# A change to a kernel

A Trainium2 kernel in raw Bass. Each change is traced through the code before it is run; then its result is given, and at the end why.

## The inputs

The reference program's inputs, by name, type and shape:

~~~text
x: float32 [32, 64, 512]
ctx_4096: float32 [32, 64, 512]
g_xattn: float32 [2]
g_ffn: float32 [2]
L0_xattn_Wq: float32 [64, 64]
L0_xattn_bq: float32 [64]
L0_xattn_Wk: float32 [64, 64]
L0_xattn_bk: float32 [64]
L0_xattn_Wv: float32 [64, 64]
L0_xattn_bv: float32 [64]
L0_xattn_Wo: float32 [64, 64]
L0_xattn_bo: float32 [64]
L0_ffn_gate_w: float32 [16, 512]
L0_ffn_w_gate_up: float32 [16, 256, 512]
L0_ffn_w_down: float32 [16, 512, 128]
L0_ffn_shared_w_gate_up: float32 [1024, 512]
L0_ffn_shared_w_down: float32 [512, 512]
L1_xattn_Wq: float32 [64, 64]
L1_xattn_bq: float32 [64]
L1_xattn_Wk: float32 [64, 64]
L1_xattn_bk: float32 [64]
L1_xattn_Wv: float32 [64, 64]
L1_xattn_bv: float32 [64]
L1_xattn_Wo: float32 [64, 64]
L1_xattn_bo: float32 [64]
L1_ffn_qweight: int32 [8, 512, 16]
L1_ffn_lut4: float32 [512, 16]
L1_ffn_lut8: float32 [512, 256]
L1_ffn_bias: float32 [512]
~~~

## The kernel

This version passes the check below. Parts that the changes do not touch are left out, as marked.

~~~python
from contextlib import ExitStack
import concourse.bass as bass
from concourse import mybir
P = 128
B, C, T = 32, 64, 512
TILES = B * C // P
TC = T // P
HEADS0, WINDOW = 8, 16
HD = C // HEADS0
GROUPS = 2 * HEADS0
LEFT = WINDOW // 2
PADDED = T + WINDOW - 1
HEADS1 = 8
LH = T // HEADS1
EXPERTS, EI, SI = 16, 128, 512
SLOT_TILES = 2 * B * C // P + EXPERTS - 1
SLOTS = SLOT_TILES * P
UNROLL = 4
TURNS = (SLOT_TILES + UNROLL - 1) // UNROLL
LAST_TILES = SLOT_TILES - UNROLL * (TURNS - 1)
OF_BUFFER = (SLOT_TILES + 1) // 2, SLOT_TILES // 2
PICK_TURN = 2
WL_BANKS = 0, 1, 6, 7
CODES = 16
EPS = 1e-5
WORK = 10750
ALU = mybir.AluOpType
ACT = mybir.ActivationFunctionType
AX = mybir.AxisListType
F32, F16, I32, U32 = mybir.dt.float32, mybir.dt.float16, mybir.dt.int32, mybir.dt.uint32
CT = 64
CHUNKS = T // CT
STEPS, ROUNDS = 8, 4
QK_STEPS = ((0, 0, 2, 0), (0, 2, 2, 2), (1, 0, 2, 4), (1, 2, 2, 6), (2, 0, 4, 8), (0, 0, 4, 12))
QK_OF_GROUP = 2, 4, 5, 6
SBANK, RBANK, PB_BANKS = 4, 6, 6
AV_SLOTS = (1, 0), (1, 1), (2, 0), (2, 1), (0, 0), (0, 1), (1, 0), (1, 1)
GW = 4
SLOT = GW * T
PAIRED = 6
A_LINKS = 3
R_LINKS = 4
LATE_EXPERTS = 4
def later(i, first=1):
    return not (isinstance(i, int) and i < first)
def follows(i, n):
    return not (isinstance(i, int) and i + n >= TILES)
def build(nc, a):
    ctx = ExitStack()
    with ctx:
        def sb(name, shape, dt=F32):
            return ctx.enter_context(nc.sbuf_tensor(name, shape, dt))
        def sem(name):
            return ctx.enter_context(nc.semaphore(name))
        X = sb("X", [P, TILES, T])
        w_att = sb("w_att", [P, 8, P])
        bias_att = sb("bias_att", [P, 8])
        ident = sb("ident", [P, P])
        gates = sb("gates", [P, 4])
# ... lines 60 to 66 left out
        ctx_t = sb("ctx_t", [P, T])
        xn = sb("xn", [P, T])
        xo = sb("xo", [P, T])
        counts = xo[:, 0:(TILES + 1) * EXPERTS].rearrange("p (i e) -> p i e", e=EXPERTS)
# ... lines 71 to 78 left out
        ps = ctx.enter_context(nc.psum_tensor("ps", [P, 8, 512], F32))
        used = {}
        def carve(area, key, n):
            at = used.get(key, 0)
            used[key] = at + n
            assert used[key] <= area.shape[1], (key, used[key])
            return area[:, at:at + n]
# ... lines 86 to 92 left out
        k_pad = w1(PADDED + 1)
# ... lines 94 to 113 left out
        zr = [w1l(SLOT) for _ in range(3)]
# ... lines 115 to 153 left out
        picked = w2s(4 * T).rearrange("p (o i) -> p o i", o=4)
        to_tile = [t[:, 0:TILES * SLOT_TILES // 2].bitcast(F16).rearrange("p (c s) -> p c s", s=SLOT_TILES) for t in (xn, ctx_t)]
        bits = picked.rearrange("p o i -> p (o i)").bitcast(I32).rearrange("p (b m n) -> p b m n", b=4, n=8)
        w3 = lambda n: carve(w_exp.rearrange("p e n -> p (e n)"), 3, n)
# ... lines 158 to 168 left out
        xfT = w3(T)
        obuf = w3(T)
        m3 = w3(8)
        s3 = w3(8)
        r3 = w3(8)
        bqk = w3(2 * P).rearrange("p (a o) -> p a o", a=2)
        bias_ffn = w3(T)
        x2_rows = nc.dram_tensor("x2_rows", [B * C, T], F32, kind="Internal").ap()
        y_slots = nc.dram_tensor("y_slots", [SLOTS, T], F32, kind="Internal").ap()
        y_rows = y_slots.rearrange("(r s) d -> r s d", s=SLOT_TILES)
        x_rows = a["x"].rearrange("b c t -> (b c) t")
        c_rows = a["ctx"].rearrange("b c t -> (b c) t")
        o_rows = a["out"].rearrange("b c t -> (b c) t")
        S = {}
        for name in """zeroed small_loaded layer1_loaded shared_loaded iota_done ident_done gates_done gbias_done x_loaded ctx_loaded
                experts_loaded stats_ready veps_ready rstd_ready a_normed b_normed normed
                late_loaded
                heads_done heads_turned spread_ready q_projected k_projected v_projected q_copied k_copied v_copied
                qk_done d_done diff_read exp_done p_ready bc_done av_read pairs_added w_done r_read xo2_ready x1_done
                x1_ready a_link x2_stored x2_turned x2T_ready logits_done logits_read r_link routed gated g_done u_done
                tanh_done act_ready act_turned actT_ready down_done xffn_ready ffn_added
                c_link tri_ready counted ranked slots_ready e1_done to_row_ready d_to_tile_ready p_to_tile_ready
                ids_summed ids_ready tables_loaded
                experts_known picked_ready added
                y_col wl_turned wlT_ready const3_loaded gated_bias bias_added q3_done k3_done xn_ready
                qk3_ready v_done v3_copied prT_ready halves_ready half_mixed top_ready s3_done d_link d3_ready e3_done p3_ready pT_done av_done
                xh_ready wo3_done xo3_ready xo3_added xf_turned xfT_ready y3_done out_ready out_stored""".split():
            S[name] = sem(name)
        for u in range(UNROLL):
            S[f"gathered{u}"] = sem(f"gathered{u}")
        for b in range(2):
            for name in "turned xT_ready gu_done th2_done act2_ready act2_turned act2T_ready dn_done ysb_ready y_stored".split():
                S[f"{name}{b}"] = sem(f"{name}{b}")
        for u in range(4):
            for k in range(2):
                S[f"rows{u}{k}_gathered"] = sem(f"rows{u}{k}_gathered")
        s = type("Sems", (), S)
        def S_(name):
            return S[name]
        def windows(t, start, n, step, width):
            return bass.AP(t.tensor, t.offset + start, [list(t.ap[0]), [step, n], [1, width]])
        def chunk_windows(t, start):
            return bass.AP(t.tensor, t.offset + start, [list(t.ap[0]), [CT, 4], [1, GW], [1, CT]])
        def spread_bank(m, c):
            return (2 + 4 * m + c) % PB_BANKS
        def half_slot(n):
            slot, h = AV_SLOTS[n]
            return zr[slot][:, h * (SLOT // 2):(h + 1) * (SLOT // 2)]
        def token_of(h):
            return token[:, h * 8:(h + 1) * 8].unsqueeze(2).unsqueeze(3).broadcast_to([P, TILES // 2, 2, SLOT_TILES])
        N_FIRST = 2 + 2 + 1
        N_LAYER1 = 2
        block = ctx.enter_context(nc.Block())
        @block.sync
        def _(sp):
            def load(dst, src, sm=s.small_loaded):
                sp.dma_start(dst, src).then_inc(sm, 16)
# ... lines 226 to 231 left out
            def load_x(i):
                sp.wait_ge(s.x_loaded, 16 * i)
                sp.dma_start(X[:, bass.ds(i, 1), :], x_rows[bass.ds(i * P, P), :]).then_inc(s.x_loaded, 16)
            def load_ctx(i):
                sp.wait_ge(s.v_projected, i)
                sp.dma_start(ctx_t[:, :], c_rows[bass.ds(i * P, P), :]).then_inc(s.ctx_loaded, 16)
            def load_expert(e, done=s.experts_loaded):
                sp.dma_start(w_exp[:, bass.ds(e, 1), 0:TC * 2 * EI], a["w_gu"][bass.ds(e * P, P), :]).then_inc(done, 16)
                sp.dma_start(w_exp[:, bass.ds(e, 1), TC * 2 * EI:], a["w_dn"][bass.ds(e * P, P), :]).then_inc(done, 16)
            def store_x2(i):
                sp.wait_ge(s.b_normed, i + 1)
                sp.dma_start(x2_rows[bass.ds(i * P, P), :], x2).then_inc(s.x2_stored, 16)
            def turn(i, before=True, expert=True):
                if follows(i, 1):
                    load_ctx(i + 1)
                if expert:
                    load_expert(i)
                if follows(i, 2):
                    load_x(i + 2)
                if before:
                    store_x2(i - 1)
# ... lines 253 to 267 left out
            store_x2(last)
            sp.wait_ge(s.w_done, STEPS * TILES)
            load(lut, a["lut4"], s.tables_loaded)
            load(words, a["words"], s.tables_loaded)
# ... lines 272 to 275 left out
            def store_y(it, u):
                b = u % 2
                sp.wait_ge(S_(f"ysb_ready{b}"), 2 * it + u // 2 + 1)
                sp.dma_start(y_rows[:, bass.ds(UNROLL * it + u, 1), :], ysb[b]).then_inc(S_(f"y_stored{b}"), 16)
# ... lines 280 to 290 left out
            def out_tile(i):
                sp.wait_ge(s.out_ready, i + 1)
                sp.dma_start(o_rows[bass.ds(i * P, P), :], obuf).then_inc(s.out_stored, 16)
            def next_ctx(i):
                sp.wait_ge(s.v_done, i)
                sp.dma_start(ctx_t[:, :], c_rows[bass.ds(i * P, P), :]).then_inc(s.ctx_loaded, 16)
# ... lines 297 to 308 left out
        def _(pool):
            pool.memset(w_att[:, :, :], 0.0).then_inc(s.zeroed, 1)
            pool.memset(consts[:, 0:1], -0.5).then_inc(s.iota_done, 1)
            pool.memset(k_pad, 0.0).then_inc(s.iota_done, 1)
            pool.memset(v_pad, 0.0).then_inc(s.iota_done, 1)
            pool.iota(iota16, pattern=[[1, EXPERTS]], base=0, channel_multiplier=0,
# ... lines 315 to 331 left out
            def root():
                pool.wait_ge(s.stats_ready, 1)
                pool.sem_clear(s.stats_ready)
                pool.tensor_scalar(veps[:, :], mv[:, 1:2], EPS, None, ALU.add).then_inc(s.veps_ready, 1)
                pool.wait_ge(s.veps_ready, 1)
                pool.sem_clear(s.veps_ready)
                pool.tensor_tensor(rstd[:, :], veps[:, :], consts[:, 0:1], ALU.pow).then_inc(s.rstd_ready, 1)
            def add_pairs():
                for n in range(PAIRED):
                    z = half_slot(n)
                    pool.wait_ge(s.av_read, n + 1)
                    pool.tensor_tensor(z[:, 0:SLOT // 4], z[:, 0:SLOT // 4], z[:, SLOT // 4:SLOT // 2],
                                       ALU.add).then_inc(s.pairs_added, 1)
            def add_ffn(i):
                pool.wait_ge(s.xffn_ready, i + 1)
                pool.tensor_tensor(X[:, bass.ds(i, 1), :], X[:, bass.ds(i, 1), :], xffn.unsqueeze(1),
                                   ALU.add).then_inc(s.ffn_added, 1)
            def count(i):
                pool.wait_ge(s.routed, i + 1)
                pool.wait_ge(s.counted, 2 * i + 1)
                pool.tensor_tensor(counts[:, bass.ds(i + 1, 1), :], counts[:, bass.ds(i, 1), :],
                                   onehot[:, bass.ds(i, 1), 0, :], ALU.add).then_inc(s.counted, 1)
                pool.wait_ge(s.r_link, R_LINKS * (i + 1))
                pool.wait_ge(s.counted, 2 * i + 2)
                pool.tensor_tensor(counts[:, bass.ds(i + 1, 1), :], counts[:, bass.ds(i + 1, 1), :],
                                   onehot[:, bass.ds(i, 1), 1, :], ALU.add).then_inc(s.counted, 1)
            def turn(i, before2=True, before=True, after=True):
                if before:
                    root()
                if after:
                    root()
                add_pairs()
                if before2:
                    add_ffn(i - 2)
                if before:
                    count(i - 1)
            root()
            turn(0, before2=False, before=False)
            turn(1, before2=False)
            with pool.Fori(2, TILES - 1) as i:
                turn(i)
            turn(TILES - 1, after=False)
            pool.wait_ge(s.w_done, STEPS * TILES)
            pool.memset(ones, 1.0).then_inc(s.tri_ready, 1)
            pool.memset(tri, 1.0).then_inc(s.tri_ready, 1)
            pool.iota(token, pattern=[[P, TILES]], base=0, channel_multiplier=1,
                      allow_small_or_imprecise_dtypes=True).then_inc(s.tri_ready, 1)
            pool.iota(slot_no, pattern=[[1, SLOT_TILES]], base=0, channel_multiplier=0,
                      allow_small_or_imprecise_dtypes=True).then_inc(s.tri_ready, 1)
            pool.iota(row_no, pattern=[[1, P]], base=0, channel_multiplier=0,
                      allow_small_or_imprecise_dtypes=True).then_inc(s.tri_ready, 1)
            pool.iota(codes, pattern=[[1, CODES]], base=0, channel_multiplier=0,
                      allow_small_or_imprecise_dtypes=True).then_inc(s.tri_ready, 1)
            pool.memset(low_bits.bitcast(mybir.dt.uint8), 1).then_inc(s.tri_ready, 1)
            pool.wait_ge(s.tri_ready, 7)
# ... lines 387 to 389 left out
            root()
            add_ffn(TILES - 2)
            pool.wait_ge(s.p_to_tile_ready, 1)
            pool.tensor_tensor(to_tile[1].rearrange("p (i k) s -> p i k s", k=2), to_tile[1].rearrange("p (i k) s -> p i k s", k=2),
                               token_of(1), ALU.mult).then_inc(s.p_to_tile_ready, 1)
            pool.wait_ge(s.ids_ready, 1)
            pool.wait_ge(s.x2_stored, 16 * TILES)
            pool.wait_ge(s.u_done, TILES)
            def gather_slots(t):
                n, u = divmod(t, UNROLL)
                if n:
                    pool.wait_ge(S_(f"gathered{u}"), 16 * n)
                    pool.wait_ge(S_(f"turned{u % 2}"), 2 * (n - 1) + u // 2 + 1)
                pool.indirect_dma_start(out=xg[u], out_offset=None, in_=x2_rows,
                                        in_offset=bass.IndirectOffsetOnAxis(ap=ids[:, t:t + 1], axis=0)
                                        ).then_inc(S_(f"gathered{u}"), 16)
# ... lines 406 to 413 left out
            def gather(i):
                n, u = divmod(i, 4)
                for k in range(2):
                    if n:
                        pool.wait_ge(S_(f"rows{u}{k}_gathered"), 16 * n)
                    pool.indirect_dma_start(out=yg[:, i, k, :], out_offset=None, in_=y_slots,
                                            in_offset=bass.IndirectOffsetOnAxis(ap=slot_of[:, i, k:k + 1], axis=0)
                                            ).then_inc(S_(f"rows{u}{k}_gathered"), 16)
            def add_bias(i):
                pool.wait_ge(s.normed, i + 1)
                pool.tensor_tensor(X[:, bass.ds(i, 1), :], X[:, bass.ds(i, 1), :], bias_ffn.unsqueeze(1),
                                   ALU.add).then_inc(s.bias_added, 1)
            def turn3(i):
                if follows(i, 2):
# ... lines 428 to 439 left out
            pool.wait_ge(s.gated_bias, 1)
            for i in range(TILES):
                turn3(i)
            root()
            add_bias(TILES - 1)
        @block.scalar
        def _(act_e):
            sc = act_e
            sc.dma_start(gates[:, 0:4], a["gate4"].partition_broadcast(P)).then_inc(s.small_loaded, 16)
            for h in range(2):
                sc.dma_start(bias_att[h * C:(h + 1) * C, :], a["b_att"]).then_inc(s.small_loaded, 16)
            sc.wait_ge(s.small_loaded, 16 * N_FIRST)
            sc.activation(gates[:, :], gates[:, :], ACT.Tanh).then_inc(s.gates_done, 1)
            def turned(i):
                sc.wait_ge(s.x2_turned, i + 1)
                sc.activation(x2T, ps[:, 2, :], ACT.Copy).then_inc(s.x2T_ready, 1)
            def copy_q(i):
                sc.wait_ge(s.q_projected, i + 1)
                sc.activation(q, ps[:, RBANK, :], ACT.Identity, bias=bias_att[:, 0:1]).then_inc(s.q_copied, 1)
            def copy_k(i):
                sc.wait_ge(s.k_projected, i + 1)
                if later(i):
                    sc.wait_ge(s.d_done, 4 * i)
                sc.activation(k_pad[:, LEFT:LEFT + T], ps[:, RBANK + 1, :], ACT.Identity, bias=bias_att[:, 1:2]).then_inc(s.k_copied, 1)
            def copy_v(i):
                sc.wait_ge(s.v_projected, i + 1)
                if later(i):
                    sc.wait_ge(s.w_done, STEPS * i)
                sc.activation(v_pad[:, LEFT:LEFT + T], ps[:, 3, :], ACT.Identity, bias=bias_att[:, 2:3]).then_inc(s.v_copied, 1)
            def gate_swapped(i):
                sc.wait_ge(s.w_done, STEPS * (i + 1))
                if later(i):
                    sc.wait_ge(s.x1_done, i)
                for h in range(2):
                    rows, other = slice(h * C, (h + 1) * C), slice((1 - h) * C, (2 - h) * C)
                    sc.activation(xo2[other], ps[rows, RBANK + 1, :], ACT.Identity, bias=gbias[rows, 0:1],
                                  scale=gates[rows, 0:1]).then_inc(s.xo2_ready, 1)
            def gate(i):
                sc.wait_ge(s.g_done, i + 1)
                if later(i):
                    sc.wait_ge(s.act_ready, i)
                sc.activation(th, ps[:, 0, :], ACT.Tanh, scale=0.5).then_inc(s.tanh_done, 1)
            def exps(i):
                sc.wait_ge(s.diff_read, i + 1)
                sc.activation(ps[:, SBANK:SBANK + 2, :], ps[:, SBANK:SBANK + 2, :], ACT.Exp, scale=HD ** -0.5).then_inc(s.exp_done, 1)
            def gate_ffn(i):
                sc.wait_ge(s.down_done, i + 1)
                if later(i):
                    sc.wait_ge(s.ffn_added, i)
                sc.activation(xffn, ps[:, 0, :], ACT.Copy, scale=gates[:, 2:3]).then_inc(s.xffn_ready, 1)
            def turn(i, before2=True, before=True, after=True):
                if before:
                    gate_swapped(i - 1)
                copy_v(i)
                if before2:
                    gate_ffn(i - 2)
                if before:
                    turned(i - 1)
                exps(i)
                if before:
                    gate(i - 1)
                if after:
                    copy_k(i + 1)
                    copy_q(i + 1)
# ... lines 504 to 522 left out
            def copy_xT(it, u):
                b, k = u % 2, 2 * it + u // 2
                sc.wait_ge(S_(f"turned{b}"), k + 1)
                sc.activation(xT[b], ps[:, b, :], ACT.Copy).then_inc(S_(f"xT_ready{b}"), 1)
            def copy_act2(it, u):
                b, k = u % 2, 2 * it + u // 2
                sc.wait_ge(S_(f"act2_turned{b}"), k + 1)
                sc.activation(act2T[b], ps[:, 2 + b, 0:EI], ACT.Copy).then_inc(S_(f"act2T_ready{b}"), 1)
            def copy_y(it, u):
                b, k = u % 2, 2 * it + u // 2
                sc.wait_ge(S_(f"dn_done{b}"), k + 1)
                if later(it) or u >= 2:
                    sc.wait_ge(S_(f"y_stored{b}"), 16 * k)
                sc.activation(ysb[b], ps[:, 4 + u, :], ACT.Copy).then_inc(S_(f"ysb_ready{b}"), 1)
# ... lines 537 to 557 left out
            def copy_v(i):
                sc.wait_ge(s.v_done, i + 1)
                sc.activation(vv[0], ps[:, 4, :], ACT.Identity, bias=bias_att[:, 6:7]).then_inc(s.v3_copied, 1)
                for h in range(2):
                    rows, other = slice(h * C, (h + 1) * C), slice((1 - h) * C, (2 - h) * C)
                    sc.activation(vv[1][other], ps[rows, 4, :], ACT.Identity,
                                  bias=bias_att[rows, 6:7]).then_inc(s.v3_copied, 1)
            def copy_xf(i):
                sc.wait_ge(s.xf_turned, i + 1)
                sc.activation(xfT, ps[:, 5, :], ACT.Copy).then_inc(s.xfT_ready, 1)
# ... lines 568 to 597 left out
        def _(dve):
            def part_statistics(src):
                dve.bn_stats(stats[:, :], src).then_inc(s.halves_ready, 1)
            def aggregate():
                dve.wait_ge(s.halves_ready, 1)
                dve.sem_clear(s.halves_ready)
                dve.bn_aggr(mv[:, :], stats[:, :]).then_inc(s.stats_ready, 1)
            def statistics(src):
                part_statistics(src)
                aggregate()
            def root_in():
                dve.wait_ge(s.rstd_ready, 1)
                dve.sem_clear(s.rstd_ready)
            def normalise(src, out, done):
                dve.tensor_scalar(out, src, mv[:, 0:1], rstd[:, :], ALU.subtract, ALU.mult).then_inc(done, 1)
            def row_tile(i):
                return X[:, bass.ds(i, 1), :].squeeze(1)
            sv = ps[:, SBANK:SBANK + 2, :].rearrange("p b (w t) -> p (b w) t", t=CT)
            dv = diff.rearrange("p (w t) -> p w t", t=CT)
            def per_window(t):
                return t.unsqueeze(1).broadcast_to([P, WINDOW, CT])
            def qk(i, n):
                slot, at, nw, w = QK_STEPS[n]
                if n == 0:
                    dve.wait_ge(s.q_copied, i + 1)
                    dve.wait_ge(s.k_copied, i + 1)
                if n == 0 and later(i):
                    dve.wait_ge(s.w_done, STEPS * i - 2)
                if n == 2 and later(i):
                    dve.wait_ge(s.w_done, STEPS * i)
                if n == 5:
                    dve.wait_ge(s.d_done, 4 * i + 1)
                dve.tensor_tensor(zr[slot][:, at * T:(at + nw) * T].rearrange("p (w t) -> p w t", w=nw),
                                  q.unsqueeze(1).broadcast_to([P, nw, T]), windows(k_pad, w, nw, 1, T),
                                  ALU.mult).then_inc(s.qk_done, 1)
            def scores_max(i):
                dve.wait_ge(s.d_done, 4 * (i + 1))
                dve.tensor_reduce(smax, sv.rearrange("p w t -> p t w"), AX.X, ALU.max).then_inc(s.a_link, 1)
                dve.wait_ge(s.a_link, A_LINKS * i + 1)
                dve.tensor_tensor(sv, sv, per_window(smax), ALU.subtract).then_inc(s.diff_read, 1)
            def sum_exps(i):
                dve.wait_ge(s.exp_done, i + 1)
                dve.tensor_reduce(ssum, sv.rearrange("p w t -> p t w"), AX.X, ALU.add).then_inc(s.a_link, 1)
            def invert_sums(i):
                dve.wait_ge(s.a_link, A_LINKS * i + 2)
                dve.reciprocal(srec, ssum).then_inc(s.a_link, 1)
            def normalise_exps(i):
                dve.wait_ge(s.a_link, A_LINKS * (i + 1))
                dve.tensor_tensor(dv, sv, per_window(srec), ALU.mult).then_inc(s.p_ready, 1)
            def av(i, n):
                m, par = divmod(n, 2)
                if n == 0:
                    dve.wait_ge(s.v_copied, i + 1)
                if n >= 6:
                    dve.wait_ge(s.w_done, STEPS * i + n - 5)
                bank = spread_bank(m, 2 * par)
                dve.wait_ge(s.bc_done, ROUNDS * i + m + 1)
                dve.tensor_tensor(half_slot(n).rearrange("p (w c t) -> p c w t", w=GW, c=4),
                                  ps[:, bank:bank + 2, :].rearrange("p b (h w t) -> p (b h) w t", h=2, w=GW),
                                  chunk_windows(v_pad, 4 * CT * par + GW * m), ALU.mult).then_inc(s.av_read, 1)
            def residual(i):
                dve.wait_ge(s.w_done, STEPS * (i + 1))
                dve.scalar_tensor_tensor(X[:, bass.ds(i, 1), :], ps[:, RBANK:RBANK + 1, :], gates[:, 0:1], X[:, bass.ds(i, 1), :],
                                         ALU.mult, ALU.add).then_inc(s.r_read, 1)
                dve.wait_ge(s.r_read, i + 1)
                dve.wait_ge(s.xo2_ready, 2 * (i + 1))
                dve.tensor_tensor(X[:, bass.ds(i, 1), :], X[:, bass.ds(i, 1), :], xo2.unsqueeze(1),
                                  ALU.add).then_inc(s.x1_ready, 1)
                dve.wait_ge(s.x1_ready, 1)
                dve.sem_clear(s.x1_ready)
                statistics(row_tile(i))
            def finish_residual(i):
                root_in()
                dve.sem_inc(s.x1_done, 1)
                if later(i):
                    dve.wait_ge(s.x2_stored, 16 * i)
                    dve.wait_ge(s.x2_turned, i)
                normalise(row_tile(i), x2, s.b_normed)
            def start(i):
                dve.wait_ge(s.x_loaded, 16 * (i + 1))
                dve.tensor_copy(held[:, :], consts[:, 0:1])
                part_statistics(row_tile(i))
            def finish_start(i):
                root_in()
                if later(i):
                    dve.wait_ge(s.q_projected, i)
                normalise(row_tile(i), xn[:, :], s.a_normed)
            def copy_logits(i):
                dve.wait_ge(s.logits_done, i + 1)
                dve.tensor_copy(lg, ps[:, 3, 0:EXPERTS]).then_inc(s.logits_read, 1)
            def top_logits(i):
                dve.wait_ge(s.logits_read, i + 1)
                dve.tensor_copy(held[:, :], lg[:, 0:1])
                dve.max(top, lg).then_inc(s.top_ready, 1)
            def top_experts(i):
                dve.wait_ge(s.top_ready, 1)
                dve.sem_clear(s.top_ready)
                dve.max_index(topi, top, lg).then_inc(s.r_link, 1)
                dve.tensor_tensor(margin[:, bass.ds(i, 1)], top[:, 1:2], top[:, 0:1], ALU.subtract).then_inc(s.r_link, 1)
            def expert_numbers(i):
                dve.wait_ge(s.r_link, R_LINKS * i + 2)
                dve.tensor_copy(topf, topi[:, 0:2]).then_inc(s.r_link, 1)
            def mark_experts(i):
                dve.wait_ge(s.r_link, R_LINKS * i + 3)
                for k in range(2):
                    dve.tensor_scalar(onehot[:, bass.ds(i, 1), k, :].squeeze(1), iota16, topf[:, k:k + 1], None,
                                      ALU.is_equal).then_inc(s.r_link if k else s.routed, 1)
            def gate_in(i):
                dve.wait_ge(s.tanh_done, i + 1)
                dve.scalar_tensor_tensor(th, th, 1.0, ps[:, 0, :], ALU.add, ALU.mult).then_inc(s.gated, 1)
            def up_in(i):
                dve.wait_ge(s.gated, i + 1)
                dve.wait_ge(s.u_done, i + 1)
                if later(i):
                    dve.wait_ge(s.down_done, i)
                dve.scalar_tensor_tensor(actT, th, 0.5, ps[:, 1, :], ALU.mult, ALU.mult).then_inc(s.act_ready, 1)
            dve.wait_ge(s.iota_done, 4)
            def turn(i, before=True, after=True):
                qk(i, 0)
                qk(i, 1)
                if before:
                    residual(i - 1)
                qk(i, 2)
                qk(i, 3)
                if before:
                    finish_residual(i - 1)
                for n in range(4, len(QK_STEPS)):
                    qk(i, n)
                if after:
                    start(i + 1)
                    aggregate()
                scores_max(i)
                if after:
                    finish_start(i + 1)
                if before:
                    copy_logits(i - 1)
                    top_logits(i - 1)
                sum_exps(i)
                if before:
                    gate_in(i - 1)
                invert_sums(i)
                normalise_exps(i)
                if before:
                    up_in(i - 1)
                    top_experts(i - 1)
                    expert_numbers(i - 1)
                    mark_experts(i - 1)
                for n in range(STEPS):
                    av(i, n)
# ... lines 747 to 750 left out
            for n in range(2):
                dve.tensor_tensor(gbias[:, n:n + 1], bias_att[:, 4 * n + 3:4 * n + 4], gates[:, n:n + 1],
                                  ALU.mult).then_inc(s.gbias_done, 1)
            turn(0, before=False)
            with dve.Fori(1, TILES - 1) as i:
# ... lines 756 to 762 left out
            def link(ins):
                links[0] += 1
                ins.then_inc(s.c_link, 1)
                dve.wait_ge(s.c_link, links[0])
# ... lines 767 to 796 left out
            dve.scalar_tensor_tensor(slot_of[:, :, :].rearrange("p i k -> p (i k)"), rowf, float(SLOT_TILES), base,
                                     ALU.mult, ALU.add).then_inc(s.slots_ready, 1)
            def rows_of(g):
                c = slice(8 * g, 8 * (g + 1))
                dve.tensor_tensor(to_row[:, c, :], row_no.unsqueeze(1).broadcast_to([P, 8, P]),
                                  rowf[:, c].unsqueeze(2).broadcast_to([P, 8, P]), ALU.is_equal).then_inc(s.to_row_ready, 1)
            rows_of(0)
            for h in range(2):
# ... lines 805 to 808 left out
            dve.tensor_tensor(to_tile[0].rearrange("p (i k) s -> p i k s", k=2), to_tile[0].rearrange("p (i k) s -> p i k s", k=2),
                              token_of(0), ALU.mult).then_inc(s.d_to_tile_ready, 1)
            for g in range(1, 4):
                rows_of(g)
# ... lines 813 to 816 left out
            for at in range(0, SLOT_TILES, 32):
# ... lines 818 to 821 left out
                link(dve.tensor_reduce(exp_of[0:1, at:at + n], am, AX.X, ALU.add))
            dve.tensor_scalar(exp_id[0:1, 1:1 + SLOT_TILES], exp_of[0:1, :], -1.0, None, ALU.add).then_inc(s.experts_known, 1)
            dve.wait_ge(s.down_done, TILES)
            dve.wait_ge(s.ffn_added, TILES)
            def gate_expert(it, u):
                b, k = u % 2, 2 * it + u // 2
                dve.wait_ge(S_(f"th2_done{b}"), k + 1)
                dve.scalar_tensor_tensor(th2[b], th2[b], 1.0, ps[:, 2 + b, 0:EI], ALU.add, ALU.mult).then_inc(S_(f"act2_ready{b}"), 1)
                dve.wait_ge(S_(f"act2_ready{b}"), 2 * k + 1)
                dve.scalar_tensor_tensor(act2[b], th2[b], 0.5, ps[:, 2 + b, EI:2 * EI], ALU.mult, ALU.mult).then_inc(S_(f"act2_ready{b}"), 1)
            def take_bits(shifts):
                for sh in shifts:
                    ins = dve.scalar_tensor_tensor(bits[:, :, :, sh].rearrange("p b m -> p (b m)"), words.rearrange("p b o w -> p (b o w)"), sh,
                                                   low_bits.broadcast_to([P, 4 * 4 * 16]),
                                                   ALU.logical_shift_right, ALU.bitwise_and)
                return ins
            def join_bits(b):
                link(dve.scalar_tensor_tensor(bits[:, 0], bits[:, b], b, bits[:, 0],
                                              ALU.logical_shift_left, ALU.bitwise_or))
# ... lines 841 to 863 left out
            def pick(c):
                dve.wait_ge(s.added, c + 1)
                dve.scalar_tensor_tensor(picked, code, codes[:, bass.ds(c, 1)],
                                         lut[:, :, bass.ds(c, 1)].broadcast_to([P, 4, T]),
                                         ALU.is_equal, ALU.mult).then_inc(s.picked_ready, 1)
            def add_picked(c):
                dve.wait_ge(s.picked_ready, c + 1)
                dve.tensor_tensor(wl, wl, picked, ALU.add).then_inc(s.added, 1)
            with dve.Fori(PICK_TURN, PICK_TURN + CODES // 2) as it:
                for u in range(UNROLL):
# ... lines 874 to 878 left out
            dve.wait_ge(s.const3_loaded, 16 * 5)
            dve.tensor_scalar(bias_ffn, bias_ffn, gates[:, 3:4], None, ALU.mult).then_inc(s.gated_bias, 1)
            def mix(i, n, u):
                for k in range(2):
# ... lines 883 to 886 left out
                    dve.scalar_tensor_tensor(X[:, bass.ds(i, 1), :], yg[:, bass.ds(i, 1), k, :], comb[:, k, bass.ds(i, 1)],
                                             X[:, bass.ds(i, 1), :], ALU.mult, ALU.add).then_inc(s.half_mixed, 1)
                dve.wait_ge(s.half_mixed, 1)
                dve.sem_clear(s.half_mixed)
                statistics(row_tile(i))
            def finish_mix(i):
                root_in()
                if later(i):
                    dve.wait_ge(s.q3_done, i)
                normalise(row_tile(i), xn[:, :], s.xn_ready)
            def copy_qk(i, m):
                dve.wait_ge((s.q3_done, s.k3_done)[m], i + 1)
                dve.tensor_tensor((qT, kT)[m].rearrange("p (j o) -> p j o", j=TC),
                                  ps[:, 2 + m, :].rearrange("p (j o) -> p j o", j=TC),
                                  bqk[:, m, :].unsqueeze(1).broadcast_to([P, TC, P]), ALU.add).then_inc(s.qk3_ready, 1)
            s3v = ps[:, 0:2, 0:4 * C].rearrange("p f (j e) -> p f j e", e=C)
            d3v = pr.rearrange("p (j f e) -> p f j e", f=2, e=C)
            def per_head(t):
                return t.rearrange("p (f j) -> p f j", f=2).unsqueeze(3).broadcast_to([P, 2, 4, C])
            def finish(i):
                dve.wait_ge(s.bias_added, i + 1)
                dve.wait_ge(s.y3_done, i + 1)
                if later(i):
                    dve.wait_ge(s.out_stored, 16 * i)
                dve.scalar_tensor_tensor(obuf.unsqueeze(1), ps[:, 7:8, :], gates[:, 3:4], X[:, bass.ds(i, 1), :],
                                         ALU.mult, ALU.add).then_inc(s.out_ready, 1)
            def residual3(i):
                dve.wait_ge(s.xo3_ready, i + 1)
                dve.tensor_tensor(X[:, bass.ds(i, 1), :], X[:, bass.ds(i, 1), :], xo[:, :].unsqueeze(1),
                                  ALU.add).then_inc(s.x1_ready, 1)
                dve.wait_ge(s.x1_ready, 1)
                dve.sem_clear(s.x1_ready)
                dve.sem_inc(s.xo3_added, 1)
                statistics(row_tile(i))
            def finish_residual3(i):
                root_in()
                if later(i):
                    dve.wait_ge(s.xf_turned, i)
                normalise(row_tile(i), xf, s.normed)
            def turn3(i, n, u):
# ... lines 927 to 932 left out
                dve.wait_ge(s.e3_done, i + 1)
                dve.tensor_reduce(s3, d3v, AX.X, ALU.add).then_inc(s.d_link, 1)
                dve.wait_ge(s.d_link, 3 * i + 2)
                dve.reciprocal(r3, s3).then_inc(s.d_link, 1)
                dve.wait_ge(s.d_link, 3 * i + 3)
                dve.tensor_tensor(d3v, d3v, per_head(r3), ALU.mult).then_inc(s.p3_ready, 1)
                if follows(i, 2):
                    finish_mix(i + 2)
# ... lines 941 to 958 left out
                for u in range(4):
                    turn3(4 * n + 2 + u, n + 1, u)
            for i in range(TILES - 2, TILES):
                turn3(i, 0, 0)
            residual3(TILES - 1)
            finish(TILES - 2)
            finish_residual3(TILES - 1)
            finish(TILES - 1)
        @block.tensor
        def _(pe):
            def mm(out, lhsT, rhs, start=True, stop=True, **kw):
                return pe.matmul(out, lhsT, rhs, start=start, stop=stop, **kw)
            def turn4(out, src, done):
                for j in range(4):
                    ins = pe.transpose(out[:, j * P:(j + 1) * P], src[:, j * P:(j + 1) * P], ident[:, :])
                ins.then_inc(done, 1)
            def project_q(i):
                pe.wait_ge(s.a_normed, i + 1)
                if later(i, 2):
                    pe.wait_ge(s.r_read, i - 1)
                mm(ps[:, RBANK, :], w_att[:, 0, :], xn[:, :]).then_inc(s.q_projected, 1)
            def project_k(i):
                pe.wait_ge(s.ctx_loaded, 16 * (i + 1))
                if later(i, 2):
                    pe.wait_ge(s.xo2_ready, 2 * (i - 1))
                mm(ps[:, RBANK + 1, :], w_att[:, 1, :], ctx_t[:, :]).then_inc(s.k_projected, 1)
            def project_v(i):
                mm(ps[:, 3, :], w_att[:, 2, :], ctx_t[:, :]).then_inc(s.v_projected, 1)
            def scores(i, g):
                pe.wait_ge(s.qk_done, QK_OF_GROUP[g])
                if g == 3:
                    pe.sem_clear(s.qk_done)
                slot = zr[g % 3].rearrange("p (w t) -> p w t", w=GW)
                for f in range(2):
                    for c in range(4):
                        at = (2 * c + f) * CT
                        ins = mm(ps[32 * c:32 * (c + 1), SBANK + g // 2, g % 2 * GW * CT:(g % 2 + 1) * GW * CT],
                                 heads[:, f, 0, :], slot[:, :, at:at + CT], f == 0, f == 1)
                ins.then_inc(s.d_done, 1)
            def spread_round(m):
                for f in range(2):
                    for c in range(4):
                        rows = slice(32 * c, 32 * (c + 1))
                        ins = mm(ps[:, spread_bank(m, c), f * GW * CT:(f + 1) * GW * CT], spread[rows, f, :],
                                 diff[rows, m * GW * CT:(m + 1) * GW * CT])
                ins.then_inc(s.bc_done, 1)
            def out_step(n):
                par = n % 2
                if n < PAIRED:
                    pe.wait_ge(s.pairs_added, n + 1)
                    if n == PAIRED - 1:
                        pe.sem_clear(s.pairs_added)
                else:
                    pe.wait_ge(s.av_read, n + 1)
                    if n == STEPS - 1:
                        pe.sem_clear(s.av_read)
                last_w = GW // 2 if n < PAIRED else GW
                for w in range(last_w):
                    for r in range(2):
                        rows = slice(r * C, (r + 1) * C)
                        to = r if w % 2 == 0 else 1 - r
                        ins = mm(ps[to * C:(to + 1) * C, RBANK + w % 2, par * 4 * CT:(par + 1) * 4 * CT],
                                 w_att[rows, 3, rows], half_slot(n)[rows, w * 4 * CT:(w + 1) * 4 * CT],
                                 n == 0 and w < 2, n == STEPS - 1 and w >= 2)
                ins.then_inc(s.w_done, 1)
            def outputs(i, after):
                pe.wait_ge(s.p_ready, 1)
                pe.sem_clear(s.p_ready)
                spread_round(0)
                if after:
                    pe.wait_ge(s.q_copied, i + 2)
                    pe.wait_ge(s.k_copied, i + 2)
                for m in range(1, ROUNDS):
                    pe.wait_ge(s.av_read, 2 * m - 1)
                    spread_round(m)
                    for n in ((0,), (1, 2), (3, 4, 5, 6, 7))[m - 1]:
                        out_step(n)
            def turn_x2(i):
                pe.wait_ge(s.b_normed, i + 1)
                turn4(ps[:, 2, :], x2, s.x2_turned)
            def route(i):
                pe.wait_ge(s.x2T_ready, i + 1)
                for k in range(TC):
                    ins = mm(ps[:, 3, 0:EXPERTS], x2T[:, k * P:(k + 1) * P], w_router[:, k, :], k == 0, k == TC - 1)
                ins.then_inc(s.logits_done, 1)
            def gate_up(i, half, f):
                if f == 0 and half == 0 and later(i):
                    pe.wait_ge(s.xffn_ready, i)
                for k in range(TC):
                    at = half * SI + f * P
                    ins = mm(ps[:, half, f * P:(f + 1) * P], w_sgu[:, k, at:at + P], x2T[:, k * P:(k + 1) * P],
                             k == 0, k == TC - 1)
                if f == 3:
                    ins.then_inc(s.u_done if half else s.g_done, 1)
            def down(i, f):
                if f == 0:
                    pe.wait_ge(s.act_ready, i + 1)
                ins = mm(ps[:, 0, :], actT[:, f * P:(f + 1) * P], w_sdn[:, f, :], f == 0, f == 3)
                if f == 3:
                    ins.then_inc(s.down_done, 1)
            pe.wait_ge(s.small_loaded, 16 * N_FIRST)
            pe.wait_ge(s.ident_done, 2)
            def turn(i, before2=True, before=True, after=True):
                project_v(i)
                scores(i, 0)
                if before2:
                    for f in range(4):
                        down(i - 2, f)
                scores(i, 1)
                if before:
                    turn_x2(i - 1)
                if after:
                    project_k(i + 1)
                if before:
                    pe.wait_ge(s.v_copied, i + 1)
                    route(i - 1)
                scores(i, 2)
                if before:
                    gate_up(i - 1, 0, 0)
                scores(i, 3)
                if before:
                    for f in range(1, 4):
                        gate_up(i - 1, 0, f)
                    for f in range(4):
                        gate_up(i - 1, 1, f)
                if after:
                    project_q(i + 1)
                outputs(i, after)
            project_q(0)
            project_k(0)
            pe.wait_ge(s.heads_done, 7)
            for f in range(2):
                pe.transpose(ps[:, 0, f * P:(f + 1) * P], heads[:, f, :, :].rearrange("p g j -> p (g j)"),
                             ident[:, :]).then_inc(s.heads_turned, 1)
            pe.wait_ge(s.spread_ready, 2)
            turn(0, before2=False, before=False)
            pe.wait_ge(s.shared_loaded, 16 * 3)
            turn(1, before2=False)
            with pe.Fori(2, TILES - 1) as i:
                turn(i)
            turn(TILES - 1, after=False)
            for f in range(4):
                down(TILES - 2, f)
            pe.wait_ge(s.tri_ready, 8)
            pe.wait_ge(s.counted, 2 * TILES - 1)
            def ranks(i, n, start):
                out = ps[:, 4, i * EXPERTS:(i + n) * EXPERTS].rearrange("p (i e) -> p i e", e=EXPERTS)
                for k in range(2):
                    mm(out, tri, onehot[:, i:i + n, k, :], start and k == 0, False)
                mm(out, ones, counts[:, i:i + n, :], False, False)
            ranks(0, TILES - 1, True)
            turn_x2(TILES - 1)
            route(TILES - 1)
            for f in range(2):
                gate_up(TILES - 1, 0, f)
            pe.wait_ge(s.c_link, 2)
            ranks(TILES - 1, 1, False)
            mm(ps[:, 4, TILES * EXPERTS:(TILES + 1) * EXPERTS], ones, counts[:, TILES, :], False, True).then_inc(s.ranked, 1)
            for f in range(2, 4):
                gate_up(TILES - 1, 0, f)
            for f in range(4):
                gate_up(TILES - 1, 1, f)
            for c in range(2 * TILES):
                half, at = divmod(c, TILES)
                if c % 8 == 0:
                    pe.wait_ge(s.to_row_ready, c // 8 + 1)
# ... lines 1125 to 1134 left out
            def turn_xg(it, u):
                b = u % 2
                pe.wait_ge(S_(f"gathered{u}"), 16 * (it + 1))
                turn4(ps[:, b, :], xg[u], S_(f"turned{b}"))
            def turn_act2(it, u):
                b, k = u % 2, 2 * it + u // 2
                if later(it):
                    pe.wait_ge(S_(f"ysb_ready{b}"), k - 1)
                pe.wait_ge(S_(f"act2_ready{b}"), 2 * k + 2)
                pe.transpose(ps[:, 2 + b, 0:EI], act2[b], ident[:, :]).then_inc(S_(f"act2_turned{b}"), 1)
            def expert_of(it, u):
                return pe.value_load(exp_id[0:1, bass.ds(UNROLL * it + u + 1, 1)], min_val=0, max_val=EXPERTS - 1)
            def expert_gu(it, u, e):
                b, k = u % 2, 2 * it + u // 2
                pe.wait_ge(S_(f"xT_ready{b}"), k + 1)
                for k in range(TC):
                    ins = mm(ps[:, 2 + b, 0:2 * EI], xT[b][:, k * P:(k + 1) * P],
                             w_gu[:, bass.ds(e, 1), k, :], k == 0, k == TC - 1)
                ins.then_inc(S_(f"gu_done{b}"), 1)
            def expert_down(it, u, e):
                b, k = u % 2, 2 * it + u // 2
                pe.wait_ge(S_(f"act2T_ready{b}"), k + 1)
                mm(ps[:, 4 + u, :], act2T[b], w_dn[:, bass.ds(e, 1), :]).then_inc(S_(f"dn_done{b}"), 1)
            turn_xg(0, 0)
            pe.wait_ge(s.late_loaded, 16 * 2 * LATE_EXPERTS)
# ... lines 1160 to 1171 left out
            def q3(i):
                pe.wait_ge(s.xn_ready, i + 1)
                for j in range(TC):
                    ins = mm(ps[:, 2, j * P:(j + 1) * P], xn[:, j * P:(j + 1) * P], w_att[:, 4, :])
                ins.then_inc(s.q3_done, 1)
            def k3(i):
                pe.wait_ge(s.ctx_loaded, 16 * (TILES + 1 + i))
                for j in range(TC):
                    ins = mm(ps[:, 3, j * P:(j + 1) * P], ctx_t[:, j * P:(j + 1) * P], w_att[:, 5, :])
                ins.then_inc(s.k3_done, 1)
            def v3(i):
                if later(i):
                    pe.wait_ge(s.v3_copied, 3 * i)
                mm(ps[:, 4, :], w_att[:, 6, :], ctx_t[:, :]).then_inc(s.v_done, 1)
            def scores(i):
                pe.wait_ge(s.qk3_ready, 2)
                pe.sem_clear(s.qk3_ready)
                for j in range(TC):
                    for f in range(2):
                        rows = slice(f * LH, (f + 1) * LH)
                        for b in range(2):
                            at = slice(j * P + b * C, j * P + (b + 1) * C)
                            ins = mm(ps[b * C:(b + 1) * C, f, j * C:(j + 1) * C], qT[rows, at], kT[rows, at])
                ins.then_inc(s.s3_done, 1)
            def turn_p(i):
                if later(i):
                    pe.wait_ge(s.xo3_ready, i)
                pe.wait_ge(s.p3_ready, i + 1)
                turn4(ps[:, 6, :], pr, s.pT_done)
# ... lines 1201 to 1214 left out
            def wo3(i):
                pe.wait_ge(s.xh_ready, i + 1)
                mm(ps[:, 6, :], w_att[:, 7, :], xh).then_inc(s.wo3_done, 1)
            def turn_xf(i):
                pe.wait_ge(s.normed, i + 1)
                turn4(ps[:, 5, :], xf, s.xf_turned)
# ... lines 1221 to 1267 left out
_NAMES = ["x", "ctx", "gate4", "w_att0", "w_att1", "b_att", "bq1", "bk1", "w_router", "w_sgu", "w_sdn",
          "w_gu", "w_dn", "lut4", "words", "bias"]
def kernel(**inputs):
# ... lines 1271 to 1274 left out
    def by_rows(w, chunks):
        return w.T.reshape(chunks, P, w.shape[0]).transpose(1, 0, 2)
# ... lines 1277 to 1292 left out
    for name in _NAMES:
        t = np.ascontiguousarray(laid[name])
        arrays[f"in_{name}"] = t
        aps[name] = nc.dram_tensor(f"in_{name}", t.shape, mybir.dt.from_np(t.dtype), kind="ExternalInput").ap()
    aps["out"] = nc.dram_tensor("out_0", (B, C, T), F32, kind="ExternalOutput").ap()
# ... lines 1298 to 1301 left out
~~~

## The check

Each version is built for the chip and then run in the instruction-level simulator with its race detector on. The run must end, and the outputs must be finite and agree with the reference within bounds. A version can fail by a data race, a semaphore race, a deadlock, NaN or inf, wrong values, a read of memory that it has not written, or a refusal by the build. The simulator fills memory that was never written with NaN and refuses most reads of bytes that still belong to an earlier tile. The race detector takes semaphore waits and drains, with what follows from them, as order. Queue order serves between TensorE's matmuls and transposes, except in the row-tile case below; on another engine it does not order a compute instruction's write after an earlier compute instruction's read, whatever the distance. It also counts as data races, when nothing orders them, two engines on one PSUM bank and 32-partition quadrant, reads included; two matmuls from different row tiles of one tiling mode into one bank and quadrant; and two Pool instructions in which different Q7 cores both read or both write the same 16 partitions, the cores being counted from each operand's start partition. A wait on an engine's compute instruction covers its earlier compute instructions. Most reads of SBUF or PSUM bytes last written under another tensor's name are refused, padding included.

## Change 1, to the kernel above

~~~diff
--- before.py
+++ after.py
@@ -31,8 +31,11 @@
 CT = 64
 CHUNKS = T // CT
 STEPS, ROUNDS = 8, 4
-QK_STEPS = ((0, 0, 2, 0), (0, 2, 2, 2), (1, 0, 2, 4), (1, 2, 2, 6), (2, 0, 4, 8), (0, 0, 4, 12))
-QK_OF_GROUP = 2, 4, 5, 6
+QK_STEPS = ((0, 0, 2, 0), (0, 2, 2, 2), (1, 0, 2, 4), (1, 2, 2, 6), (0, 0, 4, 12))
+QK_OF_GROUP = 2, 4, 0, 5
+SLOT_OF_GROUP = 0, 1, 2, 0
+POOL_GROUP, POOL_SLOT = 2, 2
+QBANK = 1
 SBANK, RBANK, PB_BANKS = 4, 6, 6
 AV_SLOTS = (1, 0), (1, 1), (2, 0), (2, 1), (0, 0), (0, 1), (1, 0), (1, 1)
 GW = 4
@@ -184,7 +187,7 @@
                 experts_loaded stats_ready veps_ready rstd_ready a_normed b_normed normed
                 late_loaded
                 heads_done heads_turned spread_ready q_projected k_projected v_projected q_copied k_copied v_copied
-                qk_done d_done diff_read exp_done p_ready bc_done av_read pairs_added w_done r_read xo2_ready x1_done
+                qk_done pool_qk_done d_done diff_read exp_done p_ready bc_done av_read pairs_added w_done r_read xo2_ready x1_done
                 x1_ready a_link x2_stored x2_turned x2T_ready logits_done logits_read r_link routed gated g_done u_done
                 tanh_done act_ready act_turned actT_ready down_done xffn_ready ffn_added
                 c_link tri_ready counted ranked slots_ready e1_done to_row_ready d_to_tile_ready p_to_tile_ready
@@ -355,16 +358,27 @@
                 pool.wait_ge(s.counted, 2 * i + 2)
                 pool.tensor_tensor(counts[:, bass.ds(i + 1, 1), :], counts[:, bass.ds(i + 1, 1), :],
                                    onehot[:, bass.ds(i, 1), 1, :], ALU.add).then_inc(s.counted, 1)
+            def multiply_windows(i):
+                z = zr[POOL_SLOT]
+                pool.wait_ge(s.q_copied, i + 1)
+                pool.wait_ge(s.k_copied, i + 1)
+                if later(i):
+                    pool.wait_ge(s.w_done, STEPS * i - 4)
+                for n in range(GW):
+                    at = POOL_GROUP * GW + n
+                    pool.tensor_tensor(z[:, n * T:(n + 1) * T], q, k_pad[:, at:at + T], ALU.mult).then_inc(s.pool_qk_done, 1)
             def turn(i, before2=True, before=True, after=True):
+                multiply_windows(i)
                 if before:
                     root()
+                if before2:
+                    pool.wait_ge(s.b_normed, i)
+                    add_ffn(i - 2)
                 if after:
                     root()
-                add_pairs()
-                if before2:
-                    add_ffn(i - 2)
                 if before:
                     count(i - 1)
+                add_pairs()
             root()
             turn(0, before2=False, before=False)
             turn(1, before2=False)
@@ -455,7 +469,7 @@
                 sc.activation(x2T, ps[:, 2, :], ACT.Copy).then_inc(s.x2T_ready, 1)
             def copy_q(i):
                 sc.wait_ge(s.q_projected, i + 1)
-                sc.activation(q, ps[:, RBANK, :], ACT.Identity, bias=bias_att[:, 0:1]).then_inc(s.q_copied, 1)
+                sc.activation(q, ps[:, QBANK, :], ACT.Identity, bias=bias_att[:, 0:1]).then_inc(s.q_copied, 1)
             def copy_k(i):
                 sc.wait_ge(s.k_projected, i + 1)
                 if later(i):
@@ -619,17 +633,17 @@
             def qk(i, n):
                 slot, at, nw, w = QK_STEPS[n]
                 if n == 0:
-                    dve.wait_ge(s.q_copied, i + 1)
+                    dve.wait_ge(s.q_projected, i + 1)
                     dve.wait_ge(s.k_copied, i + 1)
                 if n == 0 and later(i):
                     dve.wait_ge(s.w_done, STEPS * i - 2)
                 if n == 2 and later(i):
                     dve.wait_ge(s.w_done, STEPS * i)
-                if n == 5:
+                if n == 4:
                     dve.wait_ge(s.d_done, 4 * i + 1)
-                dve.tensor_tensor(zr[slot][:, at * T:(at + nw) * T].rearrange("p (w t) -> p w t", w=nw),
-                                  q.unsqueeze(1).broadcast_to([P, nw, T]), windows(k_pad, w, nw, 1, T),
-                                  ALU.mult).then_inc(s.qk_done, 1)
+                dve.scalar_tensor_tensor(zr[slot][:, at * T:(at + nw) * T].rearrange("p (w t) -> p w t", w=nw),
+                                         ps[:, QBANK, :].unsqueeze(1).broadcast_to([P, nw, T]), bias_att[:, 0:1],
+                                         windows(k_pad, w, nw, 1, T), ALU.add, ALU.mult).then_inc(s.qk_done, 1)
             def scores_max(i):
                 dve.wait_ge(s.d_done, 4 * (i + 1))
                 dve.tensor_reduce(smax, sv.rearrange("p w t -> p t w"), AX.X, ALU.max).then_inc(s.a_link, 1)
@@ -974,9 +988,9 @@
                 ins.then_inc(done, 1)
             def project_q(i):
                 pe.wait_ge(s.a_normed, i + 1)
-                if later(i, 2):
-                    pe.wait_ge(s.r_read, i - 1)
-                mm(ps[:, RBANK, :], w_att[:, 0, :], xn[:, :]).then_inc(s.q_projected, 1)
+                if later(i):
+                    pe.wait_ge(s.av_read, STEPS - 2)
+                mm(ps[:, QBANK, :], w_att[:, 0, :], xn[:, :]).then_inc(s.q_projected, 1)
             def project_k(i):
                 pe.wait_ge(s.ctx_loaded, 16 * (i + 1))
                 if later(i, 2):
@@ -985,10 +999,14 @@
             def project_v(i):
                 mm(ps[:, 3, :], w_att[:, 2, :], ctx_t[:, :]).then_inc(s.v_projected, 1)
             def scores(i, g):
-                pe.wait_ge(s.qk_done, QK_OF_GROUP[g])
+                if g == POOL_GROUP:
+                    pe.wait_ge(s.pool_qk_done, GW)
+                    pe.sem_clear(s.pool_qk_done)
+                else:
+                    pe.wait_ge(s.qk_done, QK_OF_GROUP[g])
                 if g == 3:
                     pe.sem_clear(s.qk_done)
-                slot = zr[g % 3].rearrange("p (w t) -> p w t", w=GW)
+                slot = zr[SLOT_OF_GROUP[g]].rearrange("p (w t) -> p w t", w=GW)
                 for f in range(2):
                     for c in range(4):
                         at = (2 * c + f) * CT
@@ -1026,12 +1044,13 @@
                 pe.sem_clear(s.p_ready)
                 spread_round(0)
                 if after:
-                    pe.wait_ge(s.q_copied, i + 2)
                     pe.wait_ge(s.k_copied, i + 2)
                 for m in range(1, ROUNDS):
                     pe.wait_ge(s.av_read, 2 * m - 1)
                     spread_round(m)
                     for n in ((0,), (1, 2), (3, 4, 5, 6, 7))[m - 1]:
+                        if n == PAIRED - 1 and after:
+                            project_q(i + 1)
                         out_step(n)
             def turn_x2(i):
                 pe.wait_ge(s.b_normed, i + 1)
@@ -1065,6 +1084,7 @@
                     for f in range(4):
                         down(i - 2, f)
                 scores(i, 1)
+                scores(i, 2)
                 if before:
                     turn_x2(i - 1)
                 if after:
@@ -1072,17 +1092,12 @@
                 if before:
                     pe.wait_ge(s.v_copied, i + 1)
                     route(i - 1)
-                scores(i, 2)
-                if before:
-                    gate_up(i - 1, 0, 0)
                 scores(i, 3)
                 if before:
-                    for f in range(1, 4):
+                    for f in range(4):
                         gate_up(i - 1, 0, f)
                     for f in range(4):
                         gate_up(i - 1, 1, f)
-                if after:
-                    project_q(i + 1)
                 outputs(i, after)
             project_q(0)
             project_k(0)
~~~

### Trace

1. The diff, hunk by hunk.
   - Constants: `QK_STEPS` drops to five entries and group 2 leaves it. `QK_OF_GROUP` becomes 2, 4, 0, 5. `SLOT_OF_GROUP`, `POOL_GROUP`/`POOL_SLOT` = 2 and `QBANK = 1` are new.
   - Semaphores: `pool_qk_done` is added.
   - Pool: `multiply_windows` writes `zr[2]` from `q` and `k_pad`. `add_ffn` moves between the roots behind a `b_normed` wait, and `add_pairs` goes last.
   - ACT: `copy_q` reads PSUM bank 1 instead of bank 6.
   - DVE `qk`: waits `q_projected` instead of `q_copied`, and reads bank 1 directly with a bias scalar. Step 4 takes the `d_done` wait.
   - PE `project_q`: writes bank 1 and waits `av_read` 6 instead of `r_read`.
   - PE `scores`: group 2 waits and clears `pool_qk_done`.
   - PE `outputs`: loses the `q_copied` wait and calls `project_q(i + 1)` before `out_step(5)`.
   - PE `turn`: `scores(i, 2)` comes earlier, the `gate_up` calls all follow `scores(i, 3)`, and the old `project_q` call is removed.

2. Window coverage. DVE covers windows 0-3 (slot 0), 4-7 (slot 1) and 12-15 (slot 0 again). Pool has `at = 8 + n`, so windows 8-11 go to slot 2. `SLOT_OF_GROUP` gives 0, 1, 2, 0, and `windows(k_pad, w, nw, 1, T)` starts at the same columns as `k_pad[:, at:at + T]`. All 16 windows are computed once.

3. Can Pool overwrite `zr[2]` too early? Its earlier contents are halves (2,0) and (2,1), read by out_steps 2 and 3. In turn 1 the wait is `w_done` >= 4, and in turn 7 it is >= 52 = 8*6 + 4. Both mean out_step(3) of the previous turn is complete, and PE got there only through `pairs_added`, so Pool's own in-place adds are covered too. DVE writes slot 2 again in av steps 2 and 3, after `d_done` >= 4(i+1). That order holds.

4. Slots 0 and 1. `n == 0` waits `w_done` >= 8i-2, covering out_steps 4 and 5, which read slot 0. `n == 2` waits 8i, covering 6 and 7 on slot 1. `n == 4` rewrites slot 0 behind `d_done` >= 4i+1, so scores(i, 0) has read it. Av 6 and 7 wait 8i+1 and 8i+2 for the first slot-1 halves. Nothing is exposed.

5. Semaphore `pool_qk_done`: four increments, wait 4, clear in scores(i, 2). The next increment needs `w_done` >= 8i+4, issued by PE after the clear. `qk_done` reaches 5 and is cleared at group 3; the next `qk(i+1, 0)` waits on later PE work. `av_read` is cleared at out_step 7, after the new wait for 6, and Pool's waits up to 6 are behind the `pairs_added` 6 that PE has consumed. These counts agree.

6. Bank 1 as a write target. Spread banks are (2+4m+c)%6: m=0 gives 2-5, m=1 gives 0-3, m=2 gives 4, 5, 0, 1, and m=3 gives 2-5. The last reader of bank 1 is av(i, 5), and `pe.wait_ge(s.av_read, STEPS - 2)` waits for six reads. In turn i+1 the next writer of bank 1 is gate_up(i, 1, ...), after scores(i+1, 3) has waited `qk_done` 5 and scores(i+1, 2) has waited for Pool, which waited `q_copied`. So q survives as long as it is needed.

7. Removed waits on bank 6. The `r_read` wait went with `project_q`. out_step(0) of turn i overwrites bank 6, last read by residual(i-1) on DVE, which precedes av(i, 0). PE has waited `av_read` 1, so the read is covered. Bank 7 keeps `k_copied`, with `xo2_ready` in project_k. In the last turn, av(15, 0) waits `v_copied` 16, and ACT runs gate_swapped(14) before that copy.

8. Who reads bank 1 after project_q(i)? Two engines do:
   - ACT: `sc.activation(q, ps[:, QBANK, :], ...)`, after `q_projected` >= i+1.
   - DVE: `dve.scalar_tensor_tensor(... ps[:, QBANK, :] ...)`, after `q_projected` >= i+1, `k_copied` >= i+1 and `w_done` >= 8i-2.

   Does any of DVE's waits imply that copy_q(i) is complete? ACT's turn ends with `copy_k(i + 1)` and then `copy_q(i + 1)`, so `k_copied` is raised by the instruction before the copy of q and cannot cover it.

9. Follow turn 4 into turn 5. PE issues project_q(5) and then out_step(5), raising `q_projected` to 6 and `w_done` to 38 = 8*5-2. ACT had finished copy_k(5), since outputs(4) waited `k_copied` 6, and it may start copy_q(5) once `q_projected` is 6. DVE, past av(4, 7), has all three waits for qk(5, 0) met with copy_q(5) still unfinished.

   Could PE carry the order? `pe.wait_ge(s.q_copied, i + 2)` has been removed from `outputs`, so out_steps do not depend on the copy. The only remaining waiter among the printed lines is Pool's multiply_windows(5), and it reaches DVE first through a root (`rstd_ready`) or through scores group 2, both after qk(5, 0). gate_swapped(4) on ACT follows copy_q(5), but its `xo2_ready` is waited in residual(4), after qk(5, 0) and qk(5, 1). Nothing orders the pair.

10. Is a read against a read a fault? Both touch bank 1 on all 128 partitions, hence all four quadrants. The Trainium skill's PSUM page states that ScalarE-read with VectorE-read on one bank and quadrant raises `PSUM_COLLISION` and mostly returns wrong data. The check also counts two engines on one bank and quadrant, reads included. The passing code had only ACT reading q's bank, while DVE read the SBUF `q` behind `q_copied`. The change keeps the value right and drops the separation.

11. Turn 0: the initial ACT copies are left out, so which copy is first there is not shown. If copy_k(0) precedes copy_q(0), as inside turn, the pair already meets at qk(0, 0). Every turn from 1 on shows it in printed lines.

12. New operands. `scalar_tensor_tensor` has one PSUM tensor input, one SBUF tensor and a [P, 1] SBUF scalar, all starting at partition 0, so VectorE's limit of one PSUM tensor is met. Pool touches only SBUF `q`, `k_pad` and `zr[2]`. Both are written before use: `q_copied` and `k_copied` are waited. The build should accept them.

13. Deadlock. Pool's `b_normed` >= i needs finish_residual(i-1), whose root is served just before. add_ffn(i-2) needs down(i-2), which follows scores(i, 0) and waits `act_ready` from the previous turn. DVE then reaches aggregate and is served by the second root. count(i-1) needs mark_experts, which comes before av. project_q(i+1) needs finish_start(i+1), also before av, and av(i, 5), which waits only on spread round 2, issued earlier. No cycle appears.

14. Weighing: slots, semaphores and values come out consistent, and no hang is seen. The one fault is the unordered pair on bank 1, ACT's copy_q(i) against DVE's qk(i, 0) and qk(i, 1), possibly at the first turn and structural in all later ones. The forecast is a data race in the form of a PSUM bank conflict. The small doubt is whether the detector needs actual overlap in time in a given turn.

Verdict before the run: it fails with a data race (chance of passing: 5 in 100).

### Result

The version failed with a data race.

~~~text
PsumBankConflict: PSUM bank conflict (core 0): DVE READ(ps) and the earlier Activation READ(ps) both use PSUM bank 1, partitions 0-31, and nothing orders them: the earlier instruction is Activation instruction #6 and engine DVE is only synchronized with Activation instructions through #5.
Prior Instruction I-1140 : ACT Activation wait:S[q_projected]>=1 out=[dt.float32@work_set:[[10750, 128], [1, 512]]] in=[dt.float32@ps_set+512:[[4096, 128], [1, 512]], dt.float32@bias_att_set:[[8, 128], [1, 1]], 1, 0] func=ActivationFunctionType.Identity  update:S[q_copied]++1
Current Instruction I-1474 : DVE TensorScalarPtr wait:S[k_copied]>=1 out=[dt.float32@w_exp_set+18432:[[24576, 128], [1, 1024]]] in=[dt.float32@ps_set+512:[[4096, 128], [0, 2], [1, 512]], dt.float32@bias_att_set:[[8, 128], [1, 1]], dt.float32@work_set+512:[[10750, 128], [1, 2], [1, 512]]] op0=AluOpType.add reverse0=False op1=AluOpType.mult reverse1=False apply_transpose=False is_tensor_scalar_addr=False is_scalar_tensor_tensor=True is_tensor_tensor_scan=False negate_second_output=False  update:S[qk_done]++1
~~~

## Trying a fix

Steps 8 to 10 of the trace already found this pair. I-1140 is `copy_q(0)`, ACT instruction #6, reading bank 1; I-1474 is `qk(0, 0)` on DVE, ordered only through #5 by `k_copied` >= 1. The new `q_projected` wait omits the copy; `q_copied` supplies it.

~~~diff
--- before.py
+++ after.py
@@ -634,5 +634,5 @@
                 slot, at, nw, w = QK_STEPS[n]
                 if n == 0:
-                    dve.wait_ge(s.q_projected, i + 1)
+                    dve.wait_ge(s.q_copied, i + 1)
                     dve.wait_ge(s.k_copied, i + 1)
                 if n == 0 and later(i):
~~~

`copy_q(i)` raises `q_copied` to i + 1 only after its read of bank 1, and all five DVE steps follow the wait. The copy itself waits for `q_projected`, so the projection stays covered. ACT issues the copy without needing a later DVE step, so no cycle appears, and no count changes. DVE still reads PSUM and Pool keeps its group. The remaining risk is a second fault in the moved Pool or TensorE work that this early stop hid. Chance of passing: 86 in 100.

The patched version passed the check.

The passing run confirms that the wait for `q_copied` closes the conflict on bank 1, and that no second fault was hidden in the moved Pool or TensorE work; the patched version was not run on a chip. The patch cures the fault. It gives up the overlap of ACT's copy with DVE's first window products, and DVE's early start on `q_projected`, while the direct PSUM read and Pool's group stay.

## Why change 1 failed

The check sets the rule: two engines on one PSUM bank and 32-partition quadrant with nothing ordering them is a race, reads included. Before the change DVE took `q` from SBUF behind `q_copied`, which also kept its later reads of the bank behind ACT's. A chip would be harmed if the reads overlap, as step 10 says. This kernel on a chip: not run.

The trace in hindsight. Steps 8 and 9 decided it, and their recount holds.

Step 10 has one false statement: "The passing code had only ACT reading q's bank". There q's bank was `RBANK`, bank 6, and DVE's `residual` read `ps[:, RBANK:RBANK + 1, :]` too. Each such read came after ACT's copy because `qk(i, 0)` had first waited for `q_copied`, and before ACT's next copy because `project_q` waited for `r_read`.

Step 11 left turn 0 open, resting on left-out lines; the message settles that the pair already conflicts there. It also closes step 14's doubt: the report rests on missing order. The pass of the patched version supports the slot, semaphore and deadlock findings in the simulator.

To carry over. Accesses by two engines to one PSUM bank and quadrant need an order in one direction or the other, reads included. When a change makes a second engine read a bank directly instead of the SBUF copy, check that one of the two reads waits for the other to complete. A wait for the matmul, or for an earlier instruction of the other engine, does not give that order.
